# Prefetch of the next image's first three x tiles on the SP queue, at the end of the row-mixing phase

A Trainium2 kernel in raw Bass, reviewed for correctness before it was run.

## The reference

~~~python
import numpy as np
import jax
import jax.numpy as jnp
def _softmax(x, axis=-1):
    return jax.nn.softmax(x, axis=axis)
def _gelu(x):
    return jax.nn.gelu(x, approximate=True)
def _silu(x):
    return jax.nn.silu(x)
def _sigmoid(x):
    return jax.nn.sigmoid(x)
def _layernorm(x, axis=-1, eps=1e-5):
    m = jnp.mean(x, axis=axis, keepdims=True)
    v = jnp.var(x, axis=axis, keepdims=True)
    return (x - m) / jnp.sqrt(v + eps)
def _scatter_add(tgt, idx, src, axis=0):
    return tgt.at[idx].add(src)
def _segment_sum(src, seg, n):
    return jax.ops.segment_sum(src, seg, n)
kernel_name = 'mk_conv_seq_d1_conv_nhwc512_d753d5'
def setup_inputs(seed: int = 0):
    np.random.seed(seed)
    _w = jnp.asarray
    def _rec_inputs():
        import jax
        import jax.numpy as jnp
        _gk = jax.random.key(seed)
        x = -9.26e-05 + 0.9999 * jax.random.normal(jax.random.fold_in(_gk, 1), (8, 96, 96, 512), jnp.float32)
        return x
    x = _rec_inputs()
    def _L0_conv_setup():
        import jax, jax.numpy as jnp
        import numpy as np
        NEG_INF = -1e+30
        def _cc_attention(q, k, v):
            B, H, W, _ = q.shape
            sv = jnp.einsum('bhwc,bgwc->bhwg', q, k)
            eye = jnp.eye(H, dtype=bool)[:, None, :]
            sv = jnp.where(eye, NEG_INF, sv)
            sh = jnp.einsum('bhwc,bhuc->bhwu', q, k)
            a = jax.nn.softmax(jnp.concatenate([sv, sh], axis=-1), axis=-1)
            av, ah = (a[..., :H], a[..., H:H + W])
            yv = jnp.einsum('bhwg,bgwc->bhwc', av, v)
            yh = jnp.einsum('bhwu,bhuc->bhwc', ah, v)
            return yv + yh
        key = jax.random.key(seed)
        ks = jax.random.split(key, 7)
        B, H, W, C = (8, 96, 96, 512)
        c = C // 8
        s = lambda n: 1.0 / np.sqrt(n)
        return {'x': jax.random.normal(ks[0], (B, H, W, C), jnp.float32), 'Wq': jax.random.normal(ks[1], (C, c), jnp.float32) * s(C), 'bq': jnp.zeros((c,), jnp.float32), 'Wk': jax.random.normal(ks[2], (C, c), jnp.float32) * s(C), 'bk': jnp.zeros((c,), jnp.float32), 'Wv': jax.random.normal(ks[3], (C, C), jnp.float32) * s(C), 'bv': jnp.zeros((C,), jnp.float32), 'gamma': jnp.float32(0.5)}
    _L0_conv_all = _L0_conv_setup()
    _L0_conv_in = {k: v for k, v in _L0_conv_all.items() if k in ('Wq', 'bq', 'Wk', 'bk', 'Wv', 'bv', 'gamma', )}
    del _L0_conv_all
    return {
        "x": x,
        "L0_conv_Wq": _L0_conv_in["Wq"],
        "L0_conv_bq": _L0_conv_in["bq"],
        "L0_conv_Wk": _L0_conv_in["Wk"],
        "L0_conv_bk": _L0_conv_in["bk"],
        "L0_conv_Wv": _L0_conv_in["Wv"],
        "L0_conv_bv": _L0_conv_in["bv"],
        "L0_conv_gamma": _L0_conv_in["gamma"],
    }
def reference(x, L0_conv_Wq, L0_conv_bq, L0_conv_Wk, L0_conv_bk, L0_conv_Wv, L0_conv_bv, L0_conv_gamma):
    import jax
    import jax.numpy as jnp
    def _L0_conv_ref(x, Wq, bq, Wk, bk, Wv, bv, gamma):
        import jax, jax.numpy as jnp
        import numpy as np
        NEG_INF = -1e+30
        def _cc_attention(q, k, v):
            B, H, W, _ = q.shape
            sv = jnp.einsum('bhwc,bgwc->bhwg', q, k)
            eye = jnp.eye(H, dtype=bool)[:, None, :]
            sv = jnp.where(eye, NEG_INF, sv)
            sh = jnp.einsum('bhwc,bhuc->bhwu', q, k)
            a = jax.nn.softmax(jnp.concatenate([sv, sh], axis=-1), axis=-1)
            av, ah = (a[..., :H], a[..., H:H + W])
            yv = jnp.einsum('bhwg,bgwc->bhwc', av, v)
            yh = jnp.einsum('bhwu,bhuc->bhwc', ah, v)
            return yv + yh
        q = jnp.einsum('bhwc,cd->bhwd', x, Wq) + bq
        k = jnp.einsum('bhwc,cd->bhwd', x, Wk) + bk
        v = jnp.einsum('bhwc,cd->bhwd', x, Wv) + bv
        y = _cc_attention(q, k, v) * gamma
        return y + x
    def _gn(v, G=32, eps=1e-5):
        B_, H_, W_, C_ = v.shape
        g = v.reshape(B_, H_, W_, G, C_ // G)
        m = jnp.mean(g, axis=(1, 2, 4), keepdims=True)
        s = jnp.var(g, axis=(1, 2, 4), keepdims=True)
        return ((g - m) / jnp.sqrt(s + eps)).reshape(v.shape)
    def _ln_c(v, eps=1e-6):
        m = jnp.mean(v, axis=-1, keepdims=True)
        s = jnp.var(v, axis=-1, keepdims=True)
        return (v - m) / jnp.sqrt(s + eps)
    def _ln_t(v, eps=1e-5):
        m = jnp.mean(v, axis=-1, keepdims=True)
        s = jnp.var(v, axis=-1, keepdims=True)
        return (v - m) / jnp.sqrt(s + eps)
    def _to_tokens(v):
        B_, H_, W_, C_ = v.shape
        return v.reshape(B_, H_ * W_, C_)
    def _from_tokens(t, like):
        return t.reshape(like.shape)
    x = _L0_conv_ref(x, L0_conv_Wq, L0_conv_bq, L0_conv_Wk, L0_conv_bk, L0_conv_Wv, L0_conv_bv, L0_conv_gamma)
    return x
_drawn_inputs = setup_inputs
def setup_inputs(seed=0):
    import zlib
    import numpy as np
    out = dict(_drawn_inputs(seed))
    spreads = {'L0_conv_bq': (0.0, 0.1), 'L0_conv_bk': (0.0, 0.1), 'L0_conv_bv': (0.0, 0.1)}
    factors = {}
    for name, (base, spread) in spreads.items():
        noise = np.random.default_rng([zlib.crc32(name.encode()), seed]).standard_normal(out[name].shape)
        drawn = base * np.exp(spread * noise) if base else spread * noise
        out[name] = jnp.asarray(drawn.astype(out[name].dtype))
    for name, factor in factors.items():
        out[name] = (out[name] * factor).astype(out[name].dtype)
    return out
~~~

## The kernel before

This version passed the check below.

~~~python
import concourse.bass as bass
from concourse import mybir
from contextlib import ExitStack
FP32 = mybir.dt.float32
FP32R = mybir.dt.float32r
ALU = mybir.AluOpType
ACT = mybir.ActivationFunctionType
AX = mybir.AxisListType
NEG_INF = -1e30
class At:
    def __init__(self, group, n, pair, buf, known):
        self.g, self.n, self.pair, self.buf, self.known = group, n, pair, buf, known
    def past(self, k):
        return self.known is None or self.known >= k
def pipeline(eng, image, count, steps):
    leads = [lead for lead, _ in steps]
    start = 2 - min(leads)
    start += start % 2
    end = count - max(leads)
    end -= (end - start) % 2
    def turn(t, j):
        for lead, step in steps:
            i = t + lead
            if j is None:
                if 0 <= i < count:
                    step(At(i, image * count + i, image * (count // 2) + i // 2, i % 2, i))
            else:
                step(At(j * 2 + i, image * count + j * 2 + i, image * (count // 2) + j + i // 2, i % 2, None))
    for t in range(-max(leads), start):
        turn(t, None)
    with eng.Fori(0, (end - start) // 2) as j:
        turn(start, j)
        turn(start + 1, j)
    for t in range(end, count - min(leads)):
        turn(t, None)
def criss_cross_attention(nc, x, w_q, b_q, w_k, b_k, w_v_in, b_v, gamma, out):
    B, H, W, C = x.shape
    D = w_q.shape[1]
    P = 128
    assert H == W and 2 * D == P and C % P == 0
    L = W
    KC = C // P
    R = 4
    GR = H // R
    TOK = R * W
    T = TOK // P
    S = 3
    GC = W // S
    PARTS = (slice(0, 2), slice(2, S))
    x_tiles = x.rearrange("b (g r) w c -> (b g) (r w) c", r=R).rearrange("n (p t) c -> n p t c", t=T)
    out_tiles = out.rearrange("b (g r) w c -> (b g) (r w) c", r=R).rearrange("n (p t) c -> n p t c", t=T)
    x_rows = x.rearrange("b (g r) w c -> (b g) w r c", r=R)
    x_cols = x.rearrange("b h (g s) c -> b g h s c", s=S)
    e_scratch = nc.dram_tensor("row_exps", (B * GR, W, R * L), FP32, kind="Internal").ap()
    wv_scratch = nc.dram_tensor("wv_parts", (2, P, KC, C), FP32, kind="Internal").ap()
    KIB = 1024
    base = 16512
    mixed_at = base
    kq_at = mixed_at + 4 * KC * H * W
    free_at = kq_at + 4 * H * W
    def at(offset, name, shape, dtype=FP32):
        return nc.alloc_sbuf_tensor_at(name, shape, dtype, offset=offset)
    class Place:
        def __init__(self, offset, end):
            self.offset, self.end = offset, end
        def tensor(self, name, shape, dtype=FP32):
            size = 4
            for n in shape[1:]:
                size *= n
            t = at(self.offset, name, shape, dtype)
            self.offset += (size + 31) // 32 * 32
            assert self.offset <= self.end, (name, self.offset, self.end)
            return t
    end_of_sbuf = 229344
    keep = Place(free_at, end_of_sbuf)
    ident = keep.tensor("ident", [P, P])
    diag = keep.tensor("diag", [L, L])
    bias_out = keep.tensor("bias_out", [P, C])
    bias_k = keep.tensor("bias_k", [P, 1])
    bias_q = keep.tensor("bias_q", [P, 1])
    gam = keep.tensor("gam", [P, 1])
    w_kq = [keep.tensor(f"w_kq_{part}", [P, KC, P], FP32R) for part in ("hi", "lo")]
    nmax_row = keep.tensor("nmax_row", [W, H])
    sum_row = keep.tensor("sum_row", [W, H])
    nmax_row_t = keep.tensor("nmax_row_t", [H, W])
    sum_row_t = keep.tensor("sum_row_t", [H, W])
    factor = keep.tensor("factor", [H, W])
    free_at = keep.offset
    mixed = at(mixed_at, "mixed", [P, KC, H * W])
    a = Place(mixed_at, kq_at)
    xa = [a.tensor(f"xa{i}", [P, T, C]) for i in range(2)]
    xt_hi = [a.tensor(f"xt_hi{i}", [P, KC, TOK], FP32R) for i in range(2)]
    xt_lo = [a.tensor(f"xt_lo{i}", [P, KC, TOK], FP32R) for i in range(2)]
    q_rows = [a.tensor(f"q_rows{i}", [D, TOK]) for i in range(2)]
    e_rows = [a.tensor(f"e_rows{i}", [W, R, L]) for i in range(2)]
    wv_raw = a.tensor("wv_raw", [P, KC, C])
    wv_parts = [a.tensor(f"wv_parts_{part}", [P, KC, C], FP32R) for part in ("hi", "lo")]
    w_kq_raw = a.tensor("w_kq_raw", [P, KC, P])
    kq = at(kq_at, "kq", [P, H * W])
    c = Place(kq_at, kq_at + 4 * H * W)
    mix_hi = [c.tensor(f"mix_hi{i}", [P, KC, P], FP32R) for i in range(2)]
    mix_lo = [c.tensor(f"mix_lo{i}", [P, KC, P], FP32R) for i in range(2)]
    assert c.offset - kq_at >= 4 * 4 * TOK
    w_v = [c.tensor(f"w_v_{part}", [P, KC, C], FP32R) for part in ("hi", "lo")]
    xo = [c.tensor(f"xo{i}", [P, T, C]) for i in range(2)]
    b = Place(free_at, end_of_sbuf)
    q_cols = [b.tensor(f"q_cols{i}", [P, S, H]) for i in range(2)]
    free_early = [b.offset]
    xc = [b.tensor("xc0", [P, S, C])]
    p_cols = [b.tensor(f"p_cols{i}", [H, S, L]) for i in range(2)]
    free_early.append(b.offset)
    pt_cols = [b.tensor(f"pt_cols{i}", [P, S * H]) for i in range(2)]
    per_query = b.tensor("per_query", [H, 8, 2, S])
    nmax_col, nmax, gap, sum_col, shrink, row_part, total, inv = (
        [per_query[:, i, j, :] for j in range(2)] for i in range(8))
    xc.append(b.tensor("xc1", [P, S, C]))
    v = Place(*free_early)
    e_in = [v.tensor(f"e_in{i}", [W, R, L]) for i in range(2)]
    factor_t = v.tensor("factor_t", [W, H])
    xr = [v.tensor(f"xr{r}", [W, C]) for r in range(2)]
    v = Place(free_early[1], end_of_sbuf)
    xr += [v.tensor(f"xr{r}", [W, C]) for r in range(2, R)]
    pt_rows = [v.tensor(f"pt_rows{i}", [L, R * W]) for i in range(2)]
    ctx = ExitStack()
    bank = [ctx.enter_context(nc.psum_tensor(f"bank{i}", [P, 512], FP32)) for i in range(8)]
    def sem(name):
        return ctx.enter_context(nc.semaphore(name))
    def sems(name, n):
        return [sem(f"{name}{i}") for i in range(n)]
    w_kq_loaded = sem("w_kq_loaded")
    w_v_loaded = sem("w_v_loaded")
    zeroed = sem("zeroed")
    consts_made = sem("consts_made")
    wv_scaled = sem("wv_scaled")
    wv_kept = sem("wv_kept")
    wv_hi_made = sem("wv_hi_made")
    wv_lo_made = sem("wv_lo_made")
    w_hi_made = sem("w_hi_made")
    w_lo_made = sem("w_lo_made")
    stored = sems("stored", 2)
    xa_loaded = sems("xa_loaded", 2)
    xt_made = sems("xt_made", KC)
    xt_hi_made = sems("xt_hi_made", KC)
    xt_lo_made = sems("xt_lo_made", KC)
    kq_made = sem("kq_made")
    kq_kept = sem("kq_kept")
    q_rows_made = sem("q_rows_made")
    row_scores_made = sem("row_scores_made")
    row_max_made = sem("row_max_made")
    row_exps_made = sem("row_exps_made")
    row_exps_kept = sems("row_exps_kept", 2)
    nmax_turned = sem("nmax_turned")
    nmax_t_made = sem("nmax_t_made")
    sum_turned = sem("sum_turned")
    sum_t_made = sem("sum_t_made")
    factor_turned = sem("factor_turned")
    factor_t_made = sem("factor_t_made")
    wv_loaded = sem("wv_loaded")
    xc_loaded = [sems(f"xc_loaded_from{cols.start}_", 2) for cols in PARTS]
    q_cols_made = sem("q_cols_made")
    padded = sem("padded")
    col_scores_made = sem("col_scores_made")
    col_scores_masked = sem("col_scores_masked")
    col_max_made = sem("col_max_made")
    joint_max_made = sem("joint_max_made")
    gap_made = sem("gap_made")
    shrink_made = sem("shrink_made")
    row_part_made = sem("row_part_made")
    total_made = sem("total_made")
    inv_made = sem("inv_made")
    factor_made = sem("factor_made")
    p_cols_made = sem("p_cols_made")
    p_cols_turned = sem("p_cols_turned")
    pt_cols_made = sem("pt_cols_made")
    col_mixed = sems("col_mixed", S)
    col_kept = sems("col_kept", S)
    xr_loaded = sems("xr_loaded", R)
    e_in_loaded = sems("e_in_loaded", 2)
    xo_loaded = sems("xo_loaded", 2)
    p_rows_made = sem("p_rows_made")
    p_rows_turned = sem("p_rows_turned")
    pt_rows_made = sem("pt_rows_made")
    row_mixed = sems("row_mixed", R)
    row_added = sems("row_added", R)
    mix_hi_made = sems("mix_hi_made", T)
    mix_lo_made = sems("mix_lo_made", T)
    projected = sems("projected", T)
    xo_biased = sem("xo_biased")
    out_made = sems("out_made", T)
    A_XT, A_KQ, A_S = 0, 4, 6
    B_Z, B_PT, B_S = 0, 4, (3, 5)
    B_NMAX, B_SUM, B_F = 4, 6, 7
    C_Z, C_PT, C_Y = 0, 4, 5
    block = ctx.enter_context(nc.Block())
    @block.sync
    def _(sp):
        for k in range(2):
            src, dst = ((w_k, w_kq_raw[:, :, 0:D]), (w_q, w_kq_raw[:, :, D:P]))[k]
            sp.dma_start(dst, src.rearrange("(k p) d -> p k d", p=P)).then_inc(w_kq_loaded, 16)
        def load_xa(n, pair, buf, late):
            if late:
                sp.wait_ge(xt_made[KC - 1], n - 1)
            sp.dma_start(xa[buf][:, :, :], x_tiles[n]).then_inc(xa_loaded[buf], 16)
        load_xa(0, 0, 0, False)
        sp.dma_start(bias_k[0:D, :], b_k.rearrange("(d o) -> d o", o=1)).then_inc(w_kq_loaded, 16)
        sp.dma_start(bias_q[D:P, :], b_q.rearrange("(d o) -> d o", o=1)).then_inc(w_kq_loaded, 16)
        load_xa(1, 0, 1, False)
        sp.dma_start(gam[:, :], gamma.rearrange("(o n) -> o n", o=1).to_broadcast([P, 1])).then_inc(stored[0], 16)
        sp.dma_start(bias_out[:, :], b_v.rearrange("(o n) -> o n", o=1).to_broadcast([P, C])).then_inc(stored[1], 16)
        sp.dma_start(wv_raw[:, :, :], w_v_in.rearrange("(k p) n -> p k n", p=P)).then_inc(w_v_loaded, 16)
        load_xa(2, 1, 0, True)
        def load_xc(image, at):
            for cols, loaded in zip(PARTS, xc_loaded):
                if at.past(2):
                    sp.wait_ge(col_mixed[cols.stop - 1], at.n - 1)
                sp.dma_start(xc[at.buf][0:H, cols, :], x_cols[image, at.g][:, cols, :]).then_inc(loaded[at.buf], 16)
        with sp.Fori(0, B) as image:
            def load_next_xa(at):
                if at.known == 4:
                    for i in range(2):
                        sp.wait_ge(stored[i], image * (GR // 2 * 16) + 16)
                if at.past(3):
                    load_xa(at.n, at.pair, at.buf, True)
            def keep_exps(at):
                sp.wait_ge(row_exps_made, at.n + 1)
                sp.dma_start(e_scratch[at.n], e_rows[at.buf][:, :, :].rearrange("w r l -> w (r l)")).then_inc(
                    row_exps_kept[at.buf], 16)
            def load_first_xc(at):
                if at.known in (2, 3):
                    g = at.known - 2
                    load_xc(image, At(g, image * GC + g, image * (GC // 2), g, g))
            pipeline(sp, image, GR, [(3, load_next_xa), (0, load_first_xc), (-2, keep_exps)])
            def load_w_v(part, half):
                chunks = slice(half * KC // 2, (half + 1) * KC // 2)
                sp.dma_start(w_v[part][:, chunks, :].bitcast(FP32), wv_scratch[part][:, chunks, :]).then_inc(
                    wv_loaded, 16)
            def load_w_v_hi(at, half):
                if at.known == GC - 1:
                    if half == 0:
                        sp.wait_ge(col_scores_made, (image + 1) * GC)
                        sp.wait_ge(wv_kept, 2 * 16)
                    load_w_v(0, half)
            pipeline(sp, image, GC, [(3, lambda at: load_w_v_hi(at, 0)), (2, lambda at: load_w_v_hi(at, 1)),
                                     (2, lambda at: load_xc(image, at) if at.past(2) else None)])
            def store_out(at):
                sp.wait_ge(out_made[T - 1], at.n + 1)
                sp.dma_start(out_tiles[at.n], xo[at.buf][:, :, :]).then_inc(stored[at.buf], 16)
            def load_xr(at):
                for r in range(R):
                    if at.known == 0 and r % 2 == 0:
                        sp.wait_ge(col_mixed[S - 1], (image + 1) * GC - 1 + r // 2)
                    if at.past(1):
                        sp.wait_ge(row_mixed[r], at.n)
                    sp.dma_start(xr[r][:, :], x_rows[at.n][:, r, :]).then_inc(xr_loaded[r], 16)
                    if at.known == 0 and r == 1:
                        load_w_v(1, 1)
            def load_exps(at):
                if at.known == 0:
                    load_w_v(1, 0)
                    sp.wait_ge(col_mixed[S - 1], (image + 1) * GC - 1)
                if at.past(2):
                    sp.wait_ge(p_rows_turned, at.n - 1)
                sp.dma_start(e_in[at.buf][:, :, :].rearrange("w r l -> w (r l)"), e_scratch[at.n]).then_inc(
                    e_in_loaded[at.buf], 16)
            def load_xo(at):
                if at.past(2):
                    sp.wait_ge(stored[at.buf], at.pair * 16 + 16)
                sp.dma_start(xo[at.buf][:, :, :], x_tiles[at.n]).then_inc(xo_loaded[at.buf], 16)
            def load_first_xa(at):
                if at.known == GR - 1:
                    following = ((image + 1) % B) * GR
                    for i in range(2):
                        load_xa(following + i, None, i, False)
                    sp.wait_ge(xt_made[KC - 1], (image + 1) * GR + 1)
                    load_xa(following + 2, None, 0, False)
            pipeline(sp, image, GR, [(-1, store_out), (2, load_xr), (4, load_exps), (1, load_xo),
                                     (1, load_first_xa)])
        for i in range(2):
            sp.wait_ge(stored[i], 16 + B * (GR // 2 * 16))
            sp.wait_ge(xa_loaded[i], (B * (GR // 2) + 2 - i) * 16)
    @block.gpsimd
    def _(pool):
        nc.gpsimd.memset(ident[:, :], 0.0)
        nc.gpsimd.memset(diag[:, :], 0.0).then_inc(zeroed, 1)
        pool.wait_ge(zeroed, 1)
        nc.gpsimd.affine_select(out=ident[:, :], in_=ident[:, :], compare_op=ALU.not_equal, fill=1.0, base=0,
                                pattern=[[-1, P]], channel_multiplier=1)
        nc.gpsimd.affine_select(out=diag[:, :], in_=diag[:, :], compare_op=ALU.not_equal, fill=NEG_INF, base=0,
                                pattern=[[-1, L]], channel_multiplier=1).then_inc(consts_made, 1)
        pads = [bias_k[D:P, :]] + [pad for i in range(2) for pad in (q_cols[i][D:P, :, :], pt_cols[i][L:P, :],
                                                                     xc[i][H:P, :, :])]
        pool.wait_ge(consts_made, 1)
        for i, pad in enumerate(pads):
            nc.gpsimd.memset(pad, 0.0).then_inc(padded, 1)
            pool.wait_ge(padded, i + 1)
        pool.wait_ge(stored[0], 16)
        pool.wait_ge(stored[1], 16)
        pool.wait_ge(w_v_loaded, 16)
        nc.gpsimd.tensor_scalar(bias_out[:, :], bias_out[:, :], gam[:, :], None, ALU.mult)
        nc.gpsimd.tensor_scalar(wv_raw[:, :, :], wv_raw[:, :, :], gam[:, :], None, ALU.mult).then_inc(wv_scaled, 1)
        pool.wait_ge(wv_scaled, 1)
        nc.gpsimd.tensor_copy(wv_parts[0][:, :, :], wv_raw[:, :, :]).then_inc(wv_hi_made, 1)
        pool.wait_ge(wv_hi_made, 1)
        nc.gpsimd.tensor_tensor(wv_parts[1][:, :, :], wv_raw[:, :, :], wv_parts[0][:, :, :].bitcast(FP32),
                                ALU.subtract).then_inc(wv_lo_made, 1)
        for i, made in enumerate((wv_hi_made, wv_lo_made)):
            pool.wait_ge(made, 1)
            pool.dma_start(wv_scratch[i], wv_parts[i][:, :, :].bitcast(FP32)).then_inc(
                wv_kept, 16)
        with pool.Fori(0, B) as image:
            def keep_q_cols(at):
                if at.known == 0:
                    pool.wait_ge(kq_kept, (image + 1) * GR)
                if at.past(2):
                    pool.wait_ge(col_scores_made, at.n - 1)
                nc.gpsimd.tensor_tensor(q_cols[at.buf][0:D, :, :], kq[D:P, :].rearrange("d (h w) -> d w h", w=W)[
                    :, bass.ds(at.g * S, S), :], bias_q[D:P, :].unsqueeze(2).to_broadcast([D, S, H]),
                    ALU.add).then_inc(q_cols_made, 1)
            pipeline(pool, image, GC, [(0, keep_q_cols)])
            def add_bias(at):
                pool.wait_ge(xo_loaded[at.buf], (at.pair + 1) * 16)
                for t in range(T):
                    last = nc.gpsimd.tensor_tensor(xo[at.buf][:, t, :], xo[at.buf][:, t, :], bias_out[:, :], ALU.add)
                last.then_inc(xo_biased, 1)
            pipeline(pool, image, GR, [(0, add_bias)])
    @block.tensor
    def _(pe):
        def turn(dst, src, n):
            return nc.tensor.transpose(dst, src, ident[0:n, 0:n])
        def three_passes(dst, lhs, rhs):
            order = [(k, i, j) for k in range(KC) for i, j in ((0, 0), (0, 1), (1, 0))]
            for k, i, j in order:
                last = nc.tensor.matmul(dst, lhs(i, k), rhs(j, k), start=(k, i, j) == order[0],
                                        stop=(k, i, j) == order[-1])
            return last
        def stay_warm(products, idle):
            for _ in range(products):
                nc.tensor.matmul(bank[idle][:, 0:TOK], w_kq[0][:, 0, :],
                                 w_kq[0][:, 0:3, :].rearrange("p k n -> p (k n)"), start=True, stop=True)
        pe.wait_ge(consts_made, 1)
        pe.wait_ge(w_lo_made, 1)
        def turn_x(at):
            pe.wait_ge(xa_loaded[at.buf], (at.pair + 1) * 16)
            for k in range(KC):
                if at.past(1):
                    pe.wait_ge(xt_lo_made[k], at.n)
                for t in range(T):
                    last = turn(bank[A_XT + k][:, t * P:(t + 1) * P], xa[at.buf][:, t, k * P:(k + 1) * P], P)
                last.then_inc(xt_made[k], 1)
        turn_x(At(0, 0, 0, 0, 0))
        with pe.Fori(0, B) as image:
            def project_kq(at):
                for k in range(KC):
                    pe.wait_ge(xt_lo_made[k], at.n + 1)
                if at.past(2):
                    pe.wait_ge(kq_kept, at.n - 1)
                three_passes(bank[A_KQ + at.buf][:, 0:TOK], lambda i, k: w_kq[i][:, k, :],
                             lambda j, k: (xt_hi, xt_lo)[j][at.buf][:, k, :]).then_inc(kq_made, 1)
            def score_rows(at):
                if at.known == GR - 1:
                    stay_warm(4, A_XT)
                pe.wait_ge(kq_kept, at.n + 1)
                pe.wait_ge(q_rows_made, at.n + 1)
                if at.past(2):
                    pe.wait_ge(row_exps_made, at.n - 1)
                for r in range(R):
                    last = nc.tensor.matmul(bank[A_S + at.buf][0:W, r * L:(r + 1) * L],
                                            q_rows[at.buf][:, r * W:(r + 1) * W],
                                            kq[0:D, bass.ds(at.g * TOK + r * W, W)], start=True, stop=True)
                last.then_inc(row_scores_made, 1)
            def turn_next_x(at):
                if at.known != 0:
                    turn_x(at)
            pipeline(pe, image, GR, [(1, turn_next_x), (0, project_kq),
                                     (-1, score_rows)])
            def turn_stats(at):
                if at.known == 0:
                    pe.wait_ge(row_max_made, (image + 1) * GR)
                    turn(bank[B_NMAX][0:H, 0:W], nmax_row[:, :], W).then_inc(nmax_turned, 1)
                if at.known == 1:
                    pe.wait_ge(row_exps_made, (image + 1) * GR)
                    turn(bank[B_SUM][0:H, 0:W], sum_row[:, :], W).then_inc(sum_turned, 1)
            def score_cols(at):
                if at.known == 1:
                    stay_warm(3, B_Z)
                if at.known == 0:
                    pe.wait_ge(padded, 7)
                pe.wait_ge(q_cols_made, at.n + 1)
                if at.past(2):
                    pe.wait_ge(col_scores_masked, at.n - 1)
                keys = kq[:, :].rearrange("d (h w) -> d w h", w=W)
                for s in range(S):
                    last = nc.tensor.matmul(bank[B_S[at.buf]][0:H, s * L:(s + 1) * L], q_cols[at.buf][:, s, :],
                                            keys[:, bass.ds(at.g * S + s, 1), :].rearrange("d o h -> d (o h)"),
                                            start=True, stop=True)
                last.then_inc(col_scores_made, 1)
            def mix_cols(at, some):
                if some[0] == (0, 0):
                    pe.wait_ge(pt_cols_made, at.n + 1)
                for s, k in some:
                    for cols, loaded in zip(PARTS, xc_loaded):
                        if (s, k) == (cols.start, 0):
                            pe.wait_ge(loaded[at.buf], (at.pair + 1) * 16)
                    if k == 0 and at.past(1):
                        pe.wait_ge(col_kept[s], at.n)
                    last = nc.tensor.matmul(bank[B_Z + s][:, k * H:(k + 1) * H], xc[at.buf][:, s, k * P:(k + 1) * P],
                                            pt_cols[at.buf][:, s * H:(s + 1) * H], start=True, stop=True)
                    if k == KC - 1:
                        last.then_inc(col_mixed[s], 1)
            products = [(s, k) for s in range(S) for k in range(KC)]
            def turn_p_cols(at):
                if at.known == 0:
                    stay_warm(6, B_Z)
                if at.known == 0:
                    pe.wait_ge(nmax_t_made, image + 1)
                pe.wait_ge(p_cols_made, at.n + 1)
                if at.past(1):
                    pe.wait_ge(pt_cols_made, at.n)
                for s in range(S):
                    last = turn(bank[B_PT][0:L, s * H:(s + 1) * H], p_cols[at.buf][:, s, :], H)
                last.then_inc(p_cols_turned, 1)
            def turn_factor(at):
                if at.known == GC - 1:
                    pe.wait_ge(factor_made, (image + 1) * GC)
                    turn(bank[B_F][0:W, 0:H], factor[:, :], H).then_inc(factor_turned, 1)
            def turn_p_cols_1(at, inside):
                if (at.known == 1) == inside:
                    turn_p_cols(at)
            pipeline(pe, image, GC, [(3, score_cols), (3, turn_stats),
                                     (1, lambda at: turn_p_cols_1(at, False)), (1, turn_factor),
                                     (0, lambda at: mix_cols(at, products[:6])),
                                     (1, lambda at: turn_p_cols_1(at, True)),
                                     (0, lambda at: mix_cols(at, products[6:]))])
            def turn_p_rows(at):
                if at.known == 0:
                    stay_warm(3, C_Y + 1)
                pe.wait_ge(p_rows_made, at.n + 1)
                if at.past(1):
                    pe.wait_ge(pt_rows_made, at.n)
                for r in range(R):
                    last = turn(bank[C_PT][0:L, r * W:(r + 1) * W], e_in[at.buf][:, r, :], W)
                last.then_inc(p_rows_turned, 1)
            def mix_rows(at):
                if at.known == 0:
                    stay_warm(4, C_Y + 1)
                pe.wait_ge(pt_rows_made, at.n + 1)
                for r in range(R):
                    if at.known == 0 and r < S:
                        pe.wait_ge(col_kept[r], (image + 1) * GC)
                    pe.wait_ge(xr_loaded[r], (at.n + 1) * 16)
                    if at.past(1):
                        pe.wait_ge(row_added[r], at.n)
                    for k in range(KC):
                        last = nc.tensor.matmul(bank[C_Z + r][:, k * W:(k + 1) * W], xr[r][:, k * P:(k + 1) * P],
                                                pt_rows[at.buf][:, r * W:(r + 1) * W], start=True, stop=True)
                    last.then_inc(row_mixed[r], 1)
            def project_v(at):
                if at.known == 0:
                    pe.wait_ge(wv_loaded, (image + 1) * (4 * 16))
                for t in range(T):
                    if at.known == GR - 1 and t == T - 1:
                        turn_x(At(0, (image + 1) * GR, (image + 1) * (GR // 2), 0, 0))
                    slot = (at.buf + t) % 2
                    pe.wait_ge(mix_lo_made[t], at.n + 1)
                    if at.past(1):
                        pe.wait_ge(out_made[t], at.n)
                    three_passes(bank[C_Y + t][:, :], lambda i, k: (mix_hi, mix_lo)[i][slot][:, k, :],
                                 lambda j, k: w_v[j][:, k, :]).then_inc(projected[t], 1)
            pipeline(pe, image, GR, [(1, mix_rows), (2, turn_p_rows), (0, project_v)])
    @block.scalar
    def _(act):
        act.wait_ge(w_kq_loaded, 4 * 16)
        act.wait_ge(padded, 1)
        nc.scalar.copy(w_kq[0][:, :, :], w_kq_raw[:, :, :]).then_inc(w_hi_made, 1)
        def split_xt(at):
            if at.past(2):
                act.wait_ge(kq_made, at.n - 1)
            for k in range(KC):
                act.wait_ge(xt_made[k], at.n + 1)
                nc.scalar.copy(xt_hi[at.buf][:, k, :], bank[A_XT + k][:, 0:TOK]).then_inc(xt_hi_made[k], 1)
        split_xt(At(0, 0, 0, 0, 0))
        with act.Fori(0, B) as image:
            def exp_rows(at):
                act.wait_ge(row_max_made, at.n + 1)
                if at.past(2):
                    act.wait_ge(row_exps_kept[at.buf], at.pair * 16)
                for r in range(R):
                    row = at.g * R + r
                    last = nc.scalar.activation(e_rows[at.buf][:, r, :], bank[A_S + at.buf][0:W, r * L:(r + 1) * L],
                                                ACT.Exp, bias=nmax_row[:, bass.ds(row, 1)],
                                                accum_out=sum_row[:, bass.ds(row, 1)])
                last.then_inc(row_exps_made, 1)
            def keep_kq(at):
                act.wait_ge(kq_made, at.n + 1)
                nc.scalar.activation(kq[:, bass.ds(at.g * TOK, TOK)].rearrange("d (p t) -> d t p", t=T),
                                     bank[A_KQ + at.buf][:, 0:TOK].rearrange("d (t p) -> d t p", t=T),
                                     ACT.Identity, bias=bias_k[:, :]).then_inc(kq_kept, 1)
            def split_next_xt(at):
                if at.known != 0:
                    split_xt(at)
            def exp_rows_before_kq(at, before):
                if (at.known != GR - 3) == before:
                    exp_rows(at)
            pipeline(act, image, GR, [(1, split_next_xt), (-2, lambda at: exp_rows_before_kq(at, True)), (0, keep_kq),
                                      (-2, lambda at: exp_rows_before_kq(at, False))])
            def keep_col(at, s):
                if at.known == 0 and s == 0:
                    act.wait_ge(wv_kept, 2 * 16)
                    for i in range(2):
                        act.wait_ge(row_exps_kept[i], (image + 1) * (GR // 2 * 16))
                act.wait_ge(col_mixed[s], at.n + 1)
                to = mixed[:, :, :].rearrange("c k (h w) -> c w k h", w=W)
                nc.scalar.copy(to[:, bass.ds(at.g * S + s, 1), :, :].rearrange("c o k h -> c (o k) h"),
                               bank[B_Z + s][:, 0:KC * H].rearrange("c (k h) -> c k h", k=KC)).then_inc(col_kept[s], 1)
            def exp_cols(at):
                act.wait_ge(joint_max_made, at.n + 1)
                for s in range(S):
                    nc.scalar.activation(p_cols[at.buf][:, s, :], p_cols[at.buf][:, s, :], ACT.Exp,
                                         bias=nmax[at.buf][:, s:s + 1], accum_out=sum_col[at.buf][:, s:s + 1])
                act.wait_ge(gap_made, at.n + 1)
                nc.scalar.activation(shrink[at.buf], gap[at.buf], ACT.Exp).then_inc(shrink_made, 1)
            def keep_pt_cols(at):
                act.wait_ge(p_cols_turned, at.n + 1)
                if at.past(2):
                    act.wait_ge(col_mixed[S - 1], at.n - 1)
                nc.scalar.copy(pt_cols[at.buf][0:L, :], bank[B_PT][0:L, 0:S * H]).then_inc(pt_cols_made, 1)
            pipeline(act, image, GC, [(1, keep_pt_cols), (0, lambda at: keep_col(at, 0)), (3, exp_cols),
                                      (0, lambda at: keep_col(at, 1)), (0, lambda at: keep_col(at, 2))])
            def keep_pt_rows(at):
                act.wait_ge(p_rows_turned, at.n + 1)
                if at.past(2):
                    act.wait_ge(row_mixed[R - 1], at.n - 1)
                nc.scalar.copy(pt_rows[at.buf][:, :], bank[C_PT][0:L, 0:R * W]).then_inc(pt_rows_made, 1)
            def split_mix(at, t):
                act.wait_ge(row_added[R - 1], at.n + 1)
                if t >= 2:
                    act.wait_ge(projected[t - 2], at.n + 1)
                elif at.past(1):
                    act.wait_ge(projected[t + T - 2], at.n)
                tokens = mixed[:, :, bass.ds(at.g * TOK, TOK)].rearrange("c k (p t) -> c t k p", t=T)
                nc.scalar.copy(mix_hi[(at.buf + t) % 2][:, :, :], tokens[:, t, :, :]).then_inc(mix_hi_made[t], 1)
            def split_first_xt(at):
                if at.known == GR - 1:
                    split_xt(At(0, (image + 1) * GR, (image + 1) * (GR // 2), 0, 0))
            pipeline(act, image, GR, [(0, lambda at: split_mix(at, 1)), (2, keep_pt_rows),
                                      (0, lambda at: split_mix(at, 2)), (0, split_first_xt), (1, lambda at: split_mix(at, 0))])
    @block.vector
    def _(dve):
        dve.wait_ge(w_hi_made, 1)
        nc.vector.tensor_tensor(w_kq[1][:, :, :], w_kq_raw[:, :, :], w_kq[0][:, :, :].bitcast(FP32),
                                ALU.subtract).then_inc(w_lo_made, 1)
        def split_xt(at):
            for k in range(KC):
                dve.wait_ge(xt_hi_made[k], at.n + 1)
                nc.vector.tensor_tensor(xt_lo[at.buf][:, k, :], bank[A_XT + k][:, 0:TOK],
                                        xt_hi[at.buf][:, k, :].bitcast(FP32), ALU.subtract).then_inc(xt_lo_made[k], 1)
        split_xt(At(0, 0, 0, 0, 0))
        with dve.Fori(0, B) as image:
            def max_rows(at):
                dve.wait_ge(row_scores_made, at.n + 1)
                nc.vector.tensor_reduce(nmax_row[:, bass.ds(at.g * R, R)],
                                        bank[A_S + at.buf][0:W, 0:R * L].rearrange("w (r l) -> w r l", r=R),
                                        axis=AX.X, op=ALU.max, negate=True).then_inc(row_max_made, 1)
            def keep_q_rows(at):
                dve.wait_ge(kq_kept, at.n + 1)
                if at.past(2):
                    dve.wait_ge(row_scores_made, at.n - 1)
                nc.vector.tensor_tensor(q_rows[at.buf][:, :], kq[D:P, bass.ds(at.g * TOK, TOK)],
                                        bias_q[D:P, :].to_broadcast([D, TOK]), ALU.add).then_inc(q_rows_made, 1)
            def split_next_xt(at):
                if at.known != 0:
                    split_xt(at)
            pipeline(dve, image, GR, [(-2, max_rows), (1, split_next_xt), (0, keep_q_rows)])
            def max_cols(at):
                dve.wait_ge(col_scores_made, at.n + 1)
                if at.past(2):
                    dve.wait_ge(p_cols_turned, at.n - 1)
                p = p_cols[at.buf]
                nc.vector.tensor_tensor(p[:, :, :], bank[B_S[at.buf]][0:H, 0:S * L].rearrange("h (s l) -> h s l", s=S),
                                        diag[:, :].unsqueeze(1).to_broadcast([H, S, L]),
                                        ALU.add).then_inc(col_scores_masked, 1)
                dve.wait_ge(col_scores_masked, at.n + 1)
                nc.vector.tensor_reduce(nmax_col[at.buf], p[:, :, :], axis=AX.X, op=ALU.max,
                                        negate=True).then_inc(col_max_made, 1)
                if at.known == 0:
                    dve.wait_ge(nmax_turned, image + 1)
                    nc.vector.tensor_copy(nmax_row_t[:, :], bank[B_NMAX][0:H, 0:W]).then_inc(nmax_t_made, 1)
                    dve.wait_ge(nmax_t_made, image + 1)
                cols = bass.ds(at.g * S, S)
                dve.wait_ge(col_max_made, at.n + 1)
                nc.vector.tensor_tensor(nmax[at.buf], nmax_col[at.buf], nmax_row_t[:, cols],
                                        ALU.min).then_inc(joint_max_made, 1)
                dve.wait_ge(joint_max_made, at.n + 1)
                nc.vector.tensor_tensor(gap[at.buf], nmax[at.buf], nmax_row_t[:, cols],
                                        ALU.subtract).then_inc(gap_made, 1)
            def normalise_cols(at):
                cols = bass.ds(at.g * S, S)
                u = at.buf
                if at.known == 0:
                    dve.wait_ge(sum_turned, image + 1)
                    nc.vector.tensor_copy(sum_row_t[:, :], bank[B_SUM][0:H, 0:W]).then_inc(sum_t_made, 1)
                    dve.wait_ge(sum_t_made, image + 1)
                dve.wait_ge(shrink_made, at.n + 1)
                nc.vector.tensor_tensor(row_part[u], shrink[u], sum_row_t[:, cols],
                                        ALU.mult).then_inc(row_part_made, 1)
                dve.wait_ge(row_part_made, at.n + 1)
                nc.vector.tensor_tensor(total[u], row_part[u], sum_col[u],
                                        ALU.add).then_inc(total_made, 1)
                dve.wait_ge(total_made, at.n + 1)
                nc.vector.reciprocal(inv[u], total[u]).then_inc(inv_made, 1)
                dve.wait_ge(inv_made, at.n + 1)
                nc.vector.tensor_tensor(p_cols[u][:, :, :], p_cols[u][:, :, :],
                                        inv[u].unsqueeze(2).to_broadcast([H, S, L]),
                                        ALU.mult).then_inc(p_cols_made, 1)
                nc.vector.tensor_tensor(factor[:, cols], shrink[u], inv[u],
                                        ALU.mult).then_inc(factor_made, 1)
            def normalise_cols_1(at, early):
                if (at.known == 1) == early:
                    normalise_cols(at)
            pipeline(dve, image, GC, [(2, lambda at: normalise_cols_1(at, True)), (3, max_cols),
                                      (2, lambda at: normalise_cols_1(at, False))])
            dve.wait_ge(factor_turned, image + 1)
            dve.wait_ge(col_mixed[S - 1], (image + 1) * GC - 1)
            nc.vector.tensor_copy(factor_t[:, :], bank[B_F][0:W, 0:H]).then_inc(factor_t_made, 1)
            dve.wait_ge(factor_t_made, image + 1)
            def normalise_rows(at):
                dve.wait_ge(e_in_loaded[at.buf], (at.pair + 1) * 16)
                e = e_in[at.buf]
                nc.vector.tensor_tensor(e[:, :, :], e[:, :, :],
                                        factor_t[:, bass.ds(at.g * R, R)].unsqueeze(2).to_broadcast([W, R, L]),
                                        ALU.mult).then_inc(p_rows_made, 1)
            def add_rows(at):
                if at.known == 0:
                    for s in range(S):
                        dve.wait_ge(col_kept[s], (image + 1) * GC)
                for r in range(R):
                    dve.wait_ge(row_mixed[r], at.n + 1)
                    tokens = mixed[:, :, bass.ds(at.g * TOK + r * W, W)]
                    nc.vector.tensor_tensor(tokens, bank[C_Z + r][:, 0:KC * W].rearrange("c (k w) -> c k w", k=KC),
                                            tokens, ALU.add).then_inc(row_added[r], 1)
            def split_mix(at, t):
                dve.wait_ge(mix_hi_made[t], at.n + 1)
                slot = (at.buf + t) % 2
                tokens = mixed[:, :, bass.ds(at.g * TOK, TOK)].rearrange("c k (p t) -> c t k p", t=T)
                nc.vector.tensor_tensor(mix_lo[slot][:, :, :], tokens[:, t, :, :],
                                        mix_hi[slot][:, :, :].bitcast(FP32), ALU.subtract).then_inc(mix_lo_made[t], 1)
            def split_first_xt(at):
                if at.known == GR - 1:
                    split_xt(At(0, (image + 1) * GR, (image + 1) * (GR // 2), 0, 0))
            def finish(at, t):
                dve.wait_ge(projected[t], at.n + 1)
                dve.wait_ge(xo_biased, at.n + 1)
                nc.vector.tensor_tensor(xo[at.buf][:, t, :], bank[C_Y + t][:, :], xo[at.buf][:, t, :],
                                        ALU.add).then_inc(out_made[t], 1)
            pipeline(dve, image, GR, [(-1, lambda at: finish(at, 2)), (2, normalise_rows), (1, add_rows),
                                      (0, lambda at: split_mix(at, 1)), (0, lambda at: finish(at, 0)),
                                      (0, lambda at: split_mix(at, 2)), (0, lambda at: finish(at, 1)),
                                      (0, split_first_xt), (1, lambda at: split_mix(at, 0))])
    ctx.close()
_INS = ["x", "L0_conv_Wq", "L0_conv_bq", "L0_conv_Wk", "L0_conv_bk", "L0_conv_Wv", "L0_conv_bv", "L0_conv_gamma"]
def kernel(**inputs):
    import numpy as _np
    import concourse.bacc as _bacc
    from concourse import mybir as _mybir
    from concourse.bass_utils import run_bass_kernel_spmd as _run
    nc = _bacc.Bacc("TRN2", target_bir_lowering=False, num_devices=1)
    arrays, args = {}, []
    for name in _INS:
        a = _np.ascontiguousarray(inputs[name])
        if a.ndim == 0:
            a = a.reshape(1)
        arrays[f"in_{name}"] = a
        args.append(nc.dram_tensor(f"in_{name}", a.shape, _mybir.dt.from_np(a.dtype), kind="ExternalInput").ap())
    out = nc.dram_tensor("out", inputs["x"].shape, _mybir.dt.float32, kind="ExternalOutput").ap()
    criss_cross_attention(nc, *args, out)
    r = _run(nc, [arrays], core_ids=[0])
    return r.results[0]["out"]
~~~

## The change

While the last row groups of an image are projected and stored, the SP queue already fetches the first three `x` tiles of the next image into the two `xa` buffers. The first two loads stay one turn ahead. The third reuses `xa[0]` and must wait until TensorE has transposed the first, so it now has its own step, `load_third_xa`, one turn later. The store of the next-to-last output group can then be issued without standing behind that wait.

~~~diff
--- before.py
+++ after.py
@@ -270,12 +270,14 @@
                 if at.known == GR - 1:
                     following = ((image + 1) % B) * GR
                     for i in range(2):
                         load_xa(following + i, None, i, False)
+            def load_third_xa(at):
+                if at.known == GR - 1:
                     sp.wait_ge(xt_made[KC - 1], (image + 1) * GR + 1)
-                    load_xa(following + 2, None, 0, False)
+                    load_xa(((image + 1) % B) * GR + 2, None, 0, False)
             pipeline(sp, image, GR, [(-1, store_out), (2, load_xr), (4, load_exps), (1, load_xo),
-                                     (1, load_first_xa)])
+                                     (1, load_first_xa), (0, load_third_xa)])
         for i in range(2):
             sp.wait_ge(stored[i], 16 + B * (GR // 2 * 16))
             sp.wait_ge(xa_loaded[i], (B * (GR // 2) + 2 - i) * 16)
     @block.gpsimd
~~~

## The check

The check is the build for the chip, then a run in the instruction-level simulator with its race detector on. The run must end, and the outputs must be finite and agree with the reference within bounds. The ways it can end:

A. it passes
B. a data race: two accesses to the same memory (SBUF, PSUM or DRAM) that nothing orders, a PSUM bank conflict among them
C. a semaphore race: a wait that different increments can meet, or an increment or clear that is not ordered with a wait and can change what the wait sees
D. deadlock or hang: instructions wait on each other for ever, whether the build finds the cycle, the simulator stops, or the run times out
E. NaN or inf turns up in an output or on the way
F. wrong values: finite, but they differ from the reference by more than the check allows
G. a read of memory that was never written or still holds another tile's data, or an access out of bounds
H. the build refuses the kernel: no space, an operand or instruction that the hardware rules do not allow, or a check of the builder such as low-precision accumulation
I. the chip stops the program with an error

## The review, before the run

**Sizes and trips.** GR = 24, GC = 32, T = 3, KC = 4, B = 8. The third SP pipeline has leads -1, 2, 4, 1, 1 and now 0. The minimum stays -1 and the maximum 4, so `start` = 4, `end` = 20 and the tail still runs t = 20..24.

`load_first_xa` sees `known == 23` at t = 22, and `load_third_xa` sees it at t = 23. Inside the Fori `known` is None and the head never reaches 23, so each fires exactly once per image.

**New SP order.**
- t = 22: store 21, load xo 23, load next tiles 0 and 1.
- t = 23: store 22, wait `xt_made[3] >= (image+1)*24+1`, load next tile 2.
- t = 24: store 23.

Before, the wait and the third load stood ahead of store 22. Only those two items have changed places.

**Deadlock.** This is the place that deserves the least trust, because SP now blocks on `out_made` before the third load.
- Store 22 needs `out_made[2] >= image*24+23`, from DVE `finish(22, 2)`. That needs `projected[2]` of group 22 and `xo_biased` of group 22. xo 22 was loaded at t = 21, and PE runs `project_v(22)` before it needs any next-image tile. This closes.
- The `xt_made` wait needs `turn_x` inside `project_v(23)`, before t == 2. That needs `xa_loaded[0]` for next tile 0 (issued at t = 22), `mix_lo_made[0..1]` of group 23 and `out_made[0..1]` of group 22. xr 23 and e_in 23 were issued at t = 21 and t = 19, and xo 23 at t = 22. None of these depends on store 22, store 23 or the third tile.
- The third tile is first read by `turn_next_x(2)` in the next image. PE can finish `project_v(23)` without it.

**xa[0] reuse.** Tile 0 is written by the first load, and PE reads it after `xa_loaded[0]`. `xt_made[KC - 1]` rises on the last chunk's last transpose; PE matmuls complete in program order, as the Trainium skill's TensorE page says. The third load still follows `sp.wait_ge(xt_made[KC - 1], (image + 1) * GR + 1)`, so neither a WAR nor a WAW hazard opens.

**Overlay with `mixed`.** xa0 and xa1 cover bytes 0..12287, which are chunk 0, tokens 0..3071, groups 0..7. Before t = 22 issues its loads, SP has waited on `out_made` for group 21. Group 23 uses tokens 8832..9215 of each chunk, which are disjoint. The later third load has only more ordering behind it.

**xo and kq.** Store 22 reads `xo[0]` after `out_made[T - 1]`, the same guard as every other store. The next image's kq writes reach xo only from tile 4. Tile 4's load sits behind both `stored[i] >= image * 192 + 16` waits, which cover stores 22 and 23 in either issue order.

**Semaphore counts.** `xa_loaded[0]` gets 2 initial loads plus 12 per image, and `xa_loaded[1]` gets 1 plus 12. The final waits `(B * (GR // 2) + 2 - i) * 16` match. Tile 0's 16 increments are complete before tile 2 is issued, because `xt_made` follows `turn_x`'s wait, so two loads never mix on one semaphore. On `stored[0]`, store 20 completed before xo 22 was loaded, so store 22 is alone there.

**Next image's late loads.** Tile 3 waits `xt_made >= n - 1` and goes to `xa[1]`, unaffected. Tile 4 waits for three transposed tiles, which includes the third. SP issues the third before leaving the image, so PE cannot starve.

**Last image.** The index `((image+1) % B) * GR + 2` wraps to tile 2, which is in bounds. PE still runs the extra `turn_x`, giving `xt_made` = 193, so the wait is met and the end waits drain the load.

**Build and numerics.** The index expression is the old `following + 2` written inline. Shapes, banks and arithmetic are unchanged, and no engine other than SP has altered code.

Chances: A 95%, B 1.5%, C 0.5%, D 1.5%, E 0.2%, F 0.5%, G 0.3%, H 0.4%, I 0.1%.
Forecast: A

## The result

The version passed the check.

## An earlier try

An earlier version of this change deadlocked:

~~~text
DeadlockException: Deadlock detected!
simulate(): machine quiescent with 5 timeline(s) still parked — deadlock:
  core 0 I-3636: parked on SemWait { wait: SyncWait { sync_type: semaphore, id: 97, ant_name: Some("barrier_Pool_Activation_PE_DVE_SP_release"), wait_mode: sem_ge_imm, wait_value: Some(1), wait_reg: None }, receive_overhead_ns: 4 }
  core 0 I-3638: parked on SemWait { wait: SyncWait { sync_type: semaphore, id: 97, ant_name: Some("barrier_Pool_Activation_PE_DVE_SP_release"), wait_mode: sem_ge_imm, wait_value: Some(1), wait_reg: None }, receive_overhead_ns: 12 }
  core 0 I-3640: parked on SemWait { wait: SyncWait { sync_type: semaphore, id: 97, ant_name: Some("barrier_Pool_Activation_PE_DVE_SP_release"), wait_mode: sem_ge_imm, wait_value: Some(1), wait_reg: None }, receive_overhead_ns: 11 }
  core 0 I-3644: parked on SemWait { wait: SyncWait { sync_type: semaphore, id: 96, ant_name: Some("barrier_Pool_Activation_PE_DVE_SP_gather"), wait_mode: sem_ge_imm, wait_value: Some(4), wait_reg: None }, receive_overhead_ns: 8 }
[cut]
~~~

From that version to this one:

~~~diff
--- before.py
+++ after.py
@@ -209,7 +209,6 @@
         sp.dma_start(bias_out[:, :], b_v.rearrange("(o n) -> o n", o=1).to_broadcast([P, C])).then_inc(stored[1], 16)
         sp.dma_start(wv_raw[:, :, :], w_v_in.rearrange("(k p) n -> p k n", p=P)).then_inc(w_v_loaded, 16)
         load_xa(2, 1, 0, True)
-        load_xa(3, 1, 1, True)
         def load_xc(image, at):
             for cols, loaded in zip(PARTS, xc_loaded):
                 if at.past(2):
@@ -220,7 +219,7 @@
                 if at.known == 4:
                     for i in range(2):
                         sp.wait_ge(stored[i], image * (GR // 2 * 16) + 16)
-                if at.past(4):
+                if at.past(3):
                     load_xa(at.n, at.pair, at.buf, True)
             def keep_exps(at):
                 sp.wait_ge(row_exps_made, at.n + 1)
@@ -272,14 +271,15 @@
                     following = ((image + 1) % B) * GR
                     for i in range(2):
                         load_xa(following + i, None, i, False)
-                    for i in range(2):
-                        sp.wait_ge(xt_made[KC - 1], (image + 1) * GR + 1 + i)
-                        load_xa(following + 2 + i, None, i, False)
+            def load_third_xa(at):
+                if at.known == GR - 1:
+                    sp.wait_ge(xt_made[KC - 1], (image + 1) * GR + 1)
+                    load_xa(((image + 1) % B) * GR + 2, None, 0, False)
             pipeline(sp, image, GR, [(-1, store_out), (2, load_xr), (4, load_exps), (1, load_xo),
-                                     (1, load_first_xa)])
+                                     (1, load_first_xa), (0, load_third_xa)])
         for i in range(2):
             sp.wait_ge(stored[i], 16 + B * (GR // 2 * 16))
-            sp.wait_ge(xa_loaded[i], (B * (GR // 2) + 2) * 16)
+            sp.wait_ge(xa_loaded[i], (B * (GR // 2) + 2 - i) * 16)
     @block.gpsimd
     def _(pool):
         nc.gpsimd.memset(ident[:, :], 0.0)
~~~

## Why

**The wait for the third tile can be met, by exactly one.** The riskiest line is `sp.wait_ge(xt_made[KC - 1], (image + 1) * GR + 1)`. PE raises `xt_made[3]` once before its loop. In each image it then raises it 23 times in `turn_next_x`, which skips `known == 0`, and once in `project_v`. That makes 1 + 24 per image, so 193 after eight images. In the last image SP asks for 7·24 + 24 + 1 = 193. There is no increment to spare.

**The earlier try asked for one more.** It ran the wait for `i` in 0 and 1, so in the last image it also asked for 194. In code order the waiter is SP, inside `load_first_xa` at t = 22, after `load_xo` has issued `xo` 23. PE's last increment is the `turn_x` inside `project_v(23)`. PE's code holds no later one, so this is an exhausted count rather than a cycle. In images 0 to 6, `turn_next_x(1)` of the following image would have met the second wait.

The tool text fits. One engine waits for the barrier's gather to reach 4, and three wait for its release. The fifth line is cut, so SP's place there rests on the count.

**Dropping the fourth load is the cure, not the move.** The version printed as the kernel before keeps the third load in `load_first_xa`, has no fourth, and passed. Tile 3 is now loaded by `load_next_xa` under `at.past(3)`, with a wait for `n - 1`. That sits in the trip of the image it belongs to, so the last image issues no tile 3 for an image after it.

**The move adds no cycle.** SP now waits for `out_made[T - 1]` of group 22 before the third load. DVE gives it in `finish(22, 2)`, first in its turn 23, from PE's `project_v(22)`. PE then reaches the `turn_x` in `project_v(23)`, which needs next tile 0, the first two `mix_lo_made` of group 23 and `out_made[0..1]` of group 22. SP issued the loads behind these by t = 22. Store 22, store 23 and the third tile are not among them.

**`xa[0]` is free when it is overwritten.** `xt_made[3]` rises on the last transpose of the last chunk, and the Trainium skill's "TensorE: Matmul & The Clock Gate" says that matmuls finish in program order. Weakening this wait by one would let the load overwrite tile 0 before PE has finished reading it (not run).

**Load counts.** `xa_loaded[0]` gets 2 + 12·8 = 98 loads and `xa_loaded[1]` gets 1 + 12·8 = 97, which is `B * (GR // 2) + 2 - i`. Keeping the earlier `+ 2` for both would leave SP waiting for a 98th load of `xa[1]` (not run).

**Overlays.** `xa0` and `xa1` take 12,288 bytes of `mixed`, chunk 0, groups 0 to 7, all projected by then. Stores 22 and 23 finish before tile 4 is loaded, by the two `stored[i]` waits.

No run shows whether issuing store 22 earlier saves time, or whether each wait on its own is needed.

## On a chip

No run on a chip is shown, so real DMA timing around the next image's loads is untested. The skill page "DMA: Bandwidth & Descriptors" warns that two DMAs in flight on one semaphore can meet a wait early; by the code, tiles 0 and 2 avoid this, since tile 2 is issued only after PE has waited for tile 0's full count.

## The review in hindsight

The review was right. The step that decided it was the last-image count: "PE still runs the extra `turn_x`, giving `xt_made` = 193, so the wait is met". That same count separates this version from the earlier try, which needed 194. It also placed store 22's wait and the third load's wait in code order against PE's `project_v(23)` and found no dependency running back.

One number is wrong, though harmless. The review says "The next image's kq writes reach xo only from tile 4". In the `c` layout, `mix_hi` and `mix_lo` take 8,192 bytes and `w_v` takes 16,384, so `xo0` starts 24,576 bytes into the region. At 1,536 bytes per tile, kq first reaches `xo` at tile 16. The guard at tile 4 is therefore earlier than `xo` needs, and the conclusion stands.

## What to carry to other kernels

When a loop prefetches for its next trip, count the increments available on the last trip, where no next trip exists to supply more. Here one extra prefetch asked for 194 of a semaphore that reaches 193, and the run deadlocked. A prefetch whose wait depends on work of the next trip belongs in that trip. When its position changes, recount the waits at the end of the program, which depend on the number of loads per buffer.
